# A change to a kernel

A Trainium2 kernel in raw Bass. Each change is traced through the code before it is run; then its result is given, and at the end why.

## The inputs

From the reference program:

~~~python
kernel_name = 'mk_conv_seq_d4_conv_nhwc384_r4_cfc780'
~~~

The reference program's inputs, by name, type and shape:

~~~text
x: float32 [16, 56, 56, 96]
L0_conv_mask_matrix: float32 [1024, 1, 49, 49]
L0_conv_norm1_scale: float32 [96]
L0_conv_norm1_bias: float32 [96]
L0_conv_qkv_w: float32 [96, 288]
L0_conv_qkv_b: float32 [288]
L0_conv_rel_bias_table: float32 [169, 12]
L0_conv_proj_w: float32 [96, 96]
L0_conv_proj_b: float32 [96]
L0_conv_norm2_scale: float32 [96]
L0_conv_norm2_bias: float32 [96]
L0_conv_mlp_w1: float32 [96, 384]
L0_conv_mlp_b1: float32 [384]
L0_conv_mlp_w2: float32 [384, 96]
L0_conv_mlp_b2: float32 [96]
L1_conv_norm1_w: float32 [96]
L1_conv_norm1_b: float32 [96]
L1_conv_qkv_w: float32 [96, 288]
L1_conv_qkv_b: float32 [288]
L1_conv_rel_bias_table: float32 [169, 12]
L1_conv_proj_w: float32 [96, 96]
L1_conv_proj_b: float32 [96]
L1_conv_norm2_w: float32 [96]
L1_conv_norm2_b: float32 [96]
L1_conv_mlp_w1: float32 [96, 384]
L1_conv_mlp_b1: float32 [384]
L1_conv_mlp_w2: float32 [384, 96]
L1_conv_mlp_b2: float32 [96]
L2_conv_norm1_w: float32 [96]
L2_conv_norm1_b: float32 [96]
L2_conv_qkv_w: float32 [288, 96]
L2_conv_qkv_b: float32 [288]
L2_conv_rel_bias_table: float32 [169, 12]
L2_conv_proj_w: float32 [96, 96]
L2_conv_proj_b: float32 [96]
L2_conv_norm2_w: float32 [96]
L2_conv_norm2_b: float32 [96]
L2_conv_fc1_w: float32 [384, 96]
L2_conv_fc1_b: float32 [384]
L2_conv_fc2_w: float32 [96, 384]
L2_conv_fc2_b: float32 [96]
L3_conv_ln1_g: float32 [96]
L3_conv_ln1_b: float32 [96]
L3_conv_qkv_w: float32 [96, 288]
L3_conv_qkv_b: float32 [288]
L3_conv_proj_w: float32 [96, 96]
L3_conv_proj_b: float32 [96]
L3_conv_rpb_table: float32 [169, 4]
L3_conv_ln2_g: float32 [96]
L3_conv_ln2_b: float32 [96]
L3_conv_fc1_w: float32 [96, 384]
L3_conv_fc1_b: float32 [384]
L3_conv_ln3_g: float32 [384]
L3_conv_ln3_b: float32 [384]
L3_conv_fc2_w: float32 [384, 96]
L3_conv_fc2_b: float32 [96]
~~~

## The kernel

This version passes the check below. Parts that the changes do not touch are left out, as marked.

~~~python
import numpy as np
import concourse.bass as bass
from concourse import mybir
from contextlib import ExitStack
F32 = mybir.dt.float32
ALU = mybir.AluOpType
ACT = mybir.ActivationFunctionType
AX = mybir.AxisListType
B, H, W, C = 16, 56, 56, 96
WS, SHIFT = 7, 3
N = WS * WS
NWR = H // WS
PAIRS_IMG = NWR * NWR // 2
ROW2 = 64
TOK = ROW2 + WS * WS
PAIR = 2 * N
IMGS = 4
GROUPS = B // IMGS
NP = IMGS * PAIRS_IMG
QUAD = 4
NQ = NP // QUAD
HID = 4 * C
HC = HID // 128
LAYERS = 4
EPS = 1e-5
HEADS = [12, 12, 12, 4]
KEYROW = 4 * N
TABLE = 2 * WS - 1
P = 128
# ... lines 30 to 44 left out
class Unit:
    def __init__(self, index, count, offset=0, pairs=0, pair_count=None):
        self.base, self.count, self.offset = index, count, offset
        self.pairs, self.pair_count = pairs, pair_count
        self.static = isinstance(index, int)
    def __add__(self, d):
        return Unit(self.base, self.count, self.offset + d, self.pairs, self.pair_count)
    def __sub__(self, d):
        return self + -d
    def pair(self, d):
        return Unit(self.pairs, self.pair_count, self.offset * QUAD + d)
    @property
    def index(self):
        return self.base + self.offset
    @property
    def done(self):
        return self.count + self.offset + 1
def constants():
# ... lines 63 to 84 left out
def build(nc, d, x_in, out):
    ctx = ExitStack()
    with ctx:
        def sb(name, shape):
            return ctx.enter_context(nc.sbuf_tensor(name, shape, F32))
        def sem(name):
            return ctx.enter_context(nc.semaphore(name))
        x = sb("x", [PAIR, 2 * NP, C])
        mask0 = sb("mask0", [TOK, 2, QUAD, N])
        mv = sb("mv", [PAIR, NP, 2])
        rstd = sb("rstd", [PAIR, NP])
        vpe = sb("vpe", [PAIR, NP])
        neghalf = sb("neghalf", [PAIR, QUAD])
        eps = sb("eps", [PAIR, QUAD])
        bst = sb("bst", [PAIR, 2, QUAD, 6])
        agg = sb("agg", [PAIR, 2, QUAD, 2])
        isum = sb("isum", [PAIR, IMGS])
        imean = sb("imean", [PAIR, IMGS])
        ident = sb("ident", [P, P])
        kmask = sb("kmask", [C, 2, 4])
        vmask = sb("vmask", [2 * N, 64])
        vones = sb("vones", [2 * N, 2])
# ... lines 107 to 114 left out
        bias = [sb(f"bias{l}", [P, 1 if l == 0 else 4, HEADS[l] * N]) for l in range(LAYERS)]
        xn = sb("xn", [PAIR, QUAD, C])
        hT = sb("hT", [C + 1, QUAD, 2, 2, N])
        QT = sb("QT", [C, 2, QUAD, PAIR])
        room = sb("room", [P, 2 * QUAD * 2 * KEYROW])
        S = sb("S", [TOK, 2, 12 * N])
        mx = sb("mx", [TOK, 2, 12])
        PT = sb("PT", [PAIR, 2, 6, 2, N])
        Vroom = sb("Vroom", [PAIR, 2 * QUAD * 2 * 108])
        rec = sb("rec", [TOK, QUAD * 12])
        Ot = sb("Ot", [TOK, QUAD, C])
        OT = sb("OT", [C + 1, QUAD, PAIR])
# ... lines 127 to 129 left out
        G = sb("G", [P, 2, HC, QUAD * PAIR])
# ... lines 131 to 135 left out
        Vbd = Vroom[:, :].rearrange("p (s j w t n) -> p s j w t n", s=2, j=QUAD, w=2, t=6)
        Vbd3 = Vroom[:, 0:2 * QUAD * 2 * 100].rearrange("p (s j w t n) -> p s j w t n", s=2, j=QUAD, w=2, t=2)
        mask4 = G[:, 0, 0, 0:4 * N].rearrange("p (a b) -> p a b", a=4)
        ps = ctx.enter_context(nc.psum_tensor("ps", [P, 8, 512], F32))
# ... lines 140 to 148 left out
        s_fin = sem("group_finished")
        a_xn, a_t1, a_ht, a_v0, a_v0e, a_k, a_ke, a_q, a_qe, a_v2, a_v2e = (sem(n) for n in (
            "xn_ready", "xnT_done", "hT_ready", "v_first_done", "v_first_ready", "k_done", "k_ready",
            "q_done", "q_ready", "v_second_done", "v_second_ready"))
        a_mb, a_sc, a_bi, a_mx, a_sub, a_exp, a_pt, a_pte = (sem(n) for n in (
            "bias_masked", "scores_done", "biased", "max_ready", "sub_ready", "exp_ready", "PT_done", "PT_ready"))
        a_pv, a_rec, a_o, a_ot, a_ote, a_y, a_res = (sem(n) for n in (
            "pv_done", "recip_ready", "o_ready", "OT_done", "OT_ready", "y_done", "residual_done"))
        s_mask = [sem("mask_even_loaded"), sem("mask_odd_loaded")]
        s_ones = sem("output_pads_set")
        s_stand = sem("waits_held")
        (x_bn, x_agg, x_mv), (a_bn, a_agg, a_mv), (m_bn, m_agg, m_mv) = (
            [sem(f"{when}_{what}") for what in ("bn_stats_done", "bn_aggr_done", "mean_var_kept")]
            for when in ("load", "attention", "mlp"))
        s_chain = sem("norm_chain")
        s_nm = sem("norm_mean_ready")
        s_avg = sem("average_done")
        s_pow = sem("image_rstd_ready")
        s_ve = sem("token_var_eps_ready")
        s_rstd = sem("token_rstd_ready")
        m_xn, m_c2, m_t, m_h, m_w1, m_g, m_w2, m_res = (sem(n) for n in (
            "mlp_xn_ready", "mlp_bias_added", "mlp_xnT_done", "mlp_hT_ready", "mlp_w1_done",
            "mlp_gelu_ready", "mlp_w2_done", "mlp_residual_done"))
        l_w1, l_g, l_bn, l_mv, l_vp, l_pow, l_n, l_t, l_e = (sem(n) for n in (
            "ln3_w1_done", "ln3_gelu_ready", "ln3_bn_done", "ln3_mean_var", "ln3_var_eps", "ln3_rstd",
            "ln3_normed", "ln3_T_done", "ln3_T_ready"))
        block = ctx.enter_context(nc.Block())
        Sps = ps[0:TOK, 0:3, 0:KEYROW]
        PTps = ps[0:PAIR, 3:5, 0:3 * P].rearrange("p b (g q) -> p b g q", q=ROW2)
        O_BANK, Z_BANK, X_BANK = 5, 6, 7
# ... lines 179 to 183 left out
        LAYER_WAITS = LAYERS * NP
        LAYER_QUADS = LAYERS * NQ
        RSTD_PHASES = 2 * LAYERS - 2
        def quad_steps(eng, base, body, full=4):
            skew, unroll = 2, 2
            pbase = base * QUAD if isinstance(base, int) else eng.snap(base * QUAD)
            for i in range(-skew, full):
                body(Unit(0, base, i, 0, pbase), i, lambda d: 0 <= i + d < NQ)
            with eng.Fori(full, NQ - skew - unroll + 1, unroll) as r:
                n = eng.snap(base + r)
                r4 = eng.snap(r * QUAD)
                n4 = eng.snap(pbase + r4)
                nc.disable_value_cache = False
                for j in range(unroll):
                    body(Unit(r, n, j, r4, n4), j, lambda d: True)
                nc.disable_value_cache = True
            for i in range(NQ - skew, NQ + skew + 1):
                body(Unit(0, base, i, 0, pbase), i, lambda d: 0 <= i + d < NQ)
        def outputs_of(nh):
            width = 2 * (C // nh) + 2
            return ps[0:TOK, O_BANK, 0:QUAD * width * nh // 2].rearrange("p (j b n) -> p j b n", j=QUAD, n=width)
        def stand(eng):
            eng.sem_inc(s_stand, 1)
        def waits(eng):
            def wait(s, p):
                if not (p.static and p.index < 0):
                    eng.wait_ge(s, p.done)
            return wait
        def runs():
            A = NWR
# ... lines 214 to 242 left out
        def mask_quad(sp, g, q, slot):
            for w in range(2):
                src = bass.AP(d["L0_conv_mask_matrix"].tensor,
                              (g * NP + q * QUAD) * (2 * N * N) + w * N * N,
                              [[N, N], [2 * N * N, QUAD], [1, N]])
                sp.dma_start(mask0[ROW2 * w:ROW2 * w + N, slot, :, :], src).then_inc(s_mask[slot], 16)
        def mask_stream(sp, g):
            with sp.Fori(2, NQ, 2) as q:
                for j in range(2):
                    sp.wait_ge(a_mb, g * NP + q * QUAD + (j - 1) * QUAD)
                    mask_quad(sp, g, q + j, j)
        TOK_DMAS = len(list(runs()))
        LOADS = TOK_DMAS
        n_const = [0]
        def stage(l):
            return room[:, 12 * N * l:12 * N * l + HEADS[l] * N]
        def load_bias(eng, l, loaded):
            nh = HEADS[l]
            for r in range(WS):
                staged = stage(l)[WS * r:WS * (r + 1), :].rearrange("p (h a b) -> p h a b", h=nh, a=WS)
                for rk in range(WS):
                    src = bass.AP(d[names(l)["table"]].tensor, (r + rk) * TABLE,
                                  [[1, WS], [TABLE * TABLE, nh], [1, WS]])
                    eng.dma_start(staged[:, :, rk, :], src).then_inc(loaded, 16)
        @block.sync
        def _(sp):
            def load(dst, src):
                sp.dma_start(dst, src).then_inc(s_const, 16)
                n_const[0] += 16
# ... lines 272 to 279 left out
                def row(name):
                    return d[k[name]].rearrange("(a n) -> a n", a=1)
                def col(name):
                    return d[k[name]].rearrange("(n a) -> n a", a=1)
# ... lines 284 to 302 left out
            with sp.Fori(1, GROUPS) as g:
                tokens(sp, g, False, s_x)
                sp.wait_ge(a_mb, g * NP)
                for q in range(2):
                    mask_quad(sp, g, q, q)
# ... lines 308 to 321 left out
        def _(pool):
# ... lines 323 to 335 left out
            for l in range(LAYERS):
                pool.dma_start(stage(l)[ROW2:ROW2 + N, :], stage(l)[0:N, :]).then_inc(s_bsec, 16)
            with pool.Fori(0, GROUPS) as g:
                xb = pool.snap((g % 2) * NP, min_val=0, max_val=NP)
                for l in range(LAYERS):
                    base = pool.snap(g * LAYER_QUADS + l * NQ)
                    mbase = base
                    def norm(k):
                        if l == 0:
                            pool.wait_ge(s_nm, g * 2 + k + 1)
                            pool.tensor_tensor(rstd[:, 0:IMGS], vpe[:, 0:IMGS], neghalf[:, 0:IMGS],
                                               ALU.pow).then_inc(s_pow, 1)
                    def token_rstd(first, phase):
                        count = (g * RSTD_PHASES + phase) * NQ
                        count = count + first.index // QUAD if first.static else pool.snap(count + first.index // QUAD)
                        four = bass.ds(first.index, QUAD)
                        pool.tensor_tensor(rstd[:, four], mv[:, four, 1], eps[:, :], ALU.add).then_inc(s_ve, 1)
                        pool.wait_ge(s_ve, count + 1)
                        stand(pool)
                        pool.tensor_tensor(rstd[:, four], rstd[:, four], neghalf[:, :], ALU.pow).then_inc(s_rstd, 1)
                    norm(0)
                    wait = waits(pool)
                    n = HEADS[l] * N
                    def masked(quad, j, s):
                        if s == 0:
                            loaded = (g * NQ + quad.index - j % 2 + 2) * 16
                            pool.wait_ge(s_mask[j % 2], loaded if quad.static else pool.snap(loaded))
                        masks_of = mask0[:, j % 2, s, :].unsqueeze(1).to_broadcast([TOK, 12, N])
                        pool.tensor_tensor(masked_bias[:, s % 2, :, :],
                                           bias[0][0:TOK, 0, :].rearrange("p (h k) -> p h k", k=N), masks_of,
                                           ALU.add).then_inc(a_mb, 1)
                    def attend(i, j, on):
                        for s in range(QUAD):
                            if l == 0 and s < 3 and on(0):
                                masked(i, j, s + 1)
                            if l == 0 and s == 3 and on(1):
                                masked(i + 1, j + 1, 0)
                            if on(0):
                                wait(a_mx, i.pair(s))
                                v = S[:, s % 2, 0:n].rearrange("p (h k) -> p h k", k=N)
                                m = mx[:, s % 2, 0:HEADS[l]].unsqueeze(2).to_broadcast([TOK, HEADS[l], N])
                                pool.tensor_tensor(v, v, m, ALU.subtract).then_inc(a_sub, 1)
                            if s == 0 and l > 0 and on(-3):
                                wait(a_mv, i - 3)
                                token_rstd(Unit((i - 3).index * QUAD, None), 2 * l - 1)
                    quad_steps(pool, base, attend, 4)
                    norm(1)
                    mwait = waits(pool)
                    def mlp(i, j0, on):
                        s = j0 % 2
                        if on(1):
                            p = i + 1
                            mwait(m_xn, p)
                            v = x[:, bass.ds(xb + p.index * QUAD, QUAD), :]
# ... lines 390 to 394 left out
                        if l == LAYERS - 1 and on(0):
                            pool.wait_ge(l_vp, g * NQ + i.index + 1)
                            pool.tensor_tensor(r3[:, s, :], vp3[:, s, :], neghalf[:, 0:QUAD],
                                               ALU.pow).then_inc(l_pow, 1)
                    quad_steps(pool, mbase, mlp)
        @block.scalar
        def _(act):
            act.wait_ge(s_memset, 2)
            load_bias(act, 0, s_braw0)
            act.wait_ge(s_const, n_const[0])
            with act.Fori(0, GROUPS) as g:
                for l in range(LAYERS):
                    base = act.snap(g * LAYER_QUADS + l * NQ)
                    mbase = base
                    wait = waits(act)
                    nh = HEADS[l]
                    blocks = nh // 2
                    def attend(i, j, on):
                        o = (j + 1) % 2
                        kind = 0 if nh == 12 else 1
                        def key_slot(a):
                            return act.activation(
                                Kbd[:, o, :, :, a, :].rearrange("p j w n -> p (j w) n"),
                                Kps.rearrange("p (g n) -> p g n", n=N), ACT.Copy, scale=kmask[:, kind, a:a + 1])
                        for s in range(QUAD):
                            e = (s + 1) % 2
                            prior = i.pair(s - 1)
                            has_prior = on(-1) if s == 0 else on(0)
                            if has_prior:
                                wait(a_sub, prior)
                                act.activation(S[:, e, 0:nh * N], S[:, e, 0:nh * N], ACT.Exp).then_inc(a_exp, 1)
                            if s == 1 and on(1):
                                wait(a_k, i + 1)
                                key_slot(0)
                                wait(a_q, i + 1)
                                act.activation(QT[:, o, :, :].rearrange("p j n -> p (j n)"), XTps, ACT.Copy,
                                               scale=float(C // nh) ** -0.5).then_inc(a_qe, 1)
                            if s == 2 and on(1):
                                key_slot(2)
# ... lines 434 to 438 left out
                            if s == 3 and on(2):
                                wait(a_t1, i + 2)
                                act.activation(hT[0:C, :, :, :, :].rearrange("p j w a n -> p (j w) a n"),
                                               XTps.rearrange("p (g n) -> p g n", n=N).unsqueeze(2)
                                               .to_broadcast([C, 2 * QUAD, 2, N]), ACT.Identity, bias=gb[:, l, 1:2],
                                               scale=gb[:, l, 0:1]).then_inc(a_ht, 1)
                            if has_prior:
                                k = min(blocks, 3)
                                banks = blocks // k
                                wait(a_pt, prior)
                                act.activation(
                                    PT[:, e, 0:blocks, :, :].rearrange("p (b t) w n -> p b (t w) n", b=banks),
                                    PTps[:, 0:banks, 0:2 * k, 0:N], ACT.Copy).then_inc(a_pte, 1)
                            if s == 1 and on(1):
                                key_slot(1)
                            if s == 2 and on(1):
                                key_slot(3).then_inc(a_ke, 1)
                    quad_steps(act, base, attend, 4)
                    mwait = waits(act)
                    lbase = g * NQ
                    def mlp(i, j0, on):
                        s = j0 % 2
                        if on(1):
# ... lines 462 to 464 left out
                            act.activation(h4[0:C, t, :, :].rearrange("p a b -> p (a b)"),
                                           ps[0:C, t, 0:QUAD * PAIR], ACT.Identity,
                                           bias=gb[:, l, 3:4], scale=gb[:, l, 2:3]).then_inc(m_h, 1)
                        if on(0):
                            mwait(m_w1, i)
                            mwait(m_w2, i - 2)
                            func = ACT.Gelu_apprx_tanh if l == 0 else ACT.Gelu
                            act.activation(G[:, s, :, :], ps[:, 2:2 + HC, 0:QUAD * PAIR], func).then_inc(m_g, 1)
                    def mlp3(i, j0, on):
                        s = j0 % 2
                        if on(1):
                            p, t = i + 1, (s + 1) % 2
                            for j in range(QUAD):
                                act.wait_ge(l_w1, (lbase + p.index) * QUAD + j + 1)
                                if j == 0 and not (p.static and p.index < 2):
                                    act.wait_ge(l_t, lbase + p.index - 1)
                                act.activation(gl[:, t, j, :], ps[0:PAIR, 1 + j % 2, 0:HID],
                                               ACT.Gelu).then_inc(l_g, 1)
                        if on(0):
                            act.wait_ge(l_t, lbase + i.index + 1)
                            mwait(m_w2, i - 2)
                            for c in range(HC):
# ... lines 487 to 489 left out
                        if on(2):
# ... lines 491 to 493 left out
                            act.activation(h4[0:C, s, :, :].rearrange("p a b -> p (a b)"),
                                           ps[0:C, 0, 0:QUAD * PAIR], ACT.Identity,
                                           bias=gb[:, l, 3:4], scale=gb[:, l, 2:3]).then_inc(m_h, 1)
                    quad_steps(act, mbase, mlp3 if l == LAYERS - 1 else mlp)
        @block.tensor
        def _(pe):
            pe.wait_ge(s_const, n_const[0])
            with pe.Fori(0, GROUPS) as g:
                for l in range(LAYERS):
                    base = pe.snap(g * LAYER_QUADS + l * NQ)
                    mbase = base
                    wait = waits(pe)
                    nh = HEADS[l]
                    blocks = nh // 2
                    Ops = outputs_of(nh)
                    def busy(bank, times):
                        for _ in range(times):
                            pe.matmul(ps[:, bank, :], ident[:, :], w2[:, :, :, :].rearrange("p l c n -> p (l c n)")[:, 0:512], start=True, stop=True)
                    def norm0(k):
                        for n in range(2):
                            busy(0, 4)
                            pe.wait_ge(s_avg, g * 8 + 4 * k + 2 * n + 1)
                            pe.matmul(ps[0:PAIR, X_BANK, 0:IMGS], average[:, :], isum[:, :],
                                      start=True, stop=True).then_inc(s_avg, 1)
                    if l == 0:
                        norm0(0)
                    def attend(i, j, on):
                        t, o = j % 2, (j + 1) % 2
                        def project(dst, col, at):
                            return pe.matmul(dst.rearrange("p (g n) -> p g n", n=N), wqkv[:, l, col:col + C], at,
                                             start=True, stop=True)
                        def values(first):
                            for jj in range(2):
                                for w in range(2):
                                    twice = hT[:, first + jj, w, :, :].rearrange("p a n -> p (a n)")
                                    at = (2 * jj + w) * C
                                    last = pe.matmul(Vps[:, at:at + C], twice, wqkv[:, l, 2 * C:3 * C],
                                                     start=True, stop=True)
                            return last
                        tokens_of = hT[:, :, :, 0, :].rearrange("p j w n -> p (j w) n")
                        for s in range(QUAD):
# ... lines 535 to 544 left out
                                wait(a_bi, prior)
                                for k in range(3 if nh == 12 else 1):
                                    rows = slice(32 * k, 32 * (k + 1)) if nh == 12 else slice(0, C)
                                    for w in range(2):
                                        q = QT[rows, t, s, 0:ROW2] if w == 0 else QT[rows, t, s, N:PAIR]
                                        out = Sps[0:ROW2, k, :] if w == 0 else Sps[ROW2:TOK, k, :]
                                        last = pe.matmul(out, q, Kbd[rows, t, s, w, :, :].rearrange("p a n -> p (a n)"),
                                                         start=True, stop=True)
                                last.then_inc(a_sc, 1)
                            if s == 0 and on(-2):
                                wait(a_ote, i - 2)
                                for p in range(QUAD):
                                    last = pe.matmul(Yps[:, C * p:C * (p + 1)], OT[:, p, :], wp[:, l, :],
                                                     start=True, stop=True)
                                last.then_inc(a_y, 1)
                            if s == 0 and on(1):
                                wait(a_ht, i + 1)
                                values(0).then_inc(a_v0, 1)
                            if s == 1 and on(1):
                                wait(a_res, i - 2)
                                project(Kps, C, tokens_of).then_inc(a_k, 1)
                                wait(a_v0e, i + 1)
                                project(XTps, 0, tokens_of).then_inc(a_q, 1)
                            if s == 2 and on(1):
                                wait(a_qe, i + 1)
                                values(2).then_inc(a_v2, 1)
                            if s == 3 and on(-1):
                                wait(a_o, i - 1)
                                if on(1):
                                    wait(a_ke, i + 1)
# ... lines 575 to 577 left out
                            if s == 3 and on(2):
                                wait(a_xn, i + 2)
                                if on(1):
                                    wait(a_v2e, i + 1)
                                for p in range(QUAD):
                                    last = pe.transpose(XTps[:, PAIR * p:PAIR * (p + 1)], xn[:, p, :],
                                                        ident[0:PAIR, 0:PAIR])
                                last.then_inc(a_t1, 1)
                            if on(-1) if s == 0 else on(0):
                                wait(a_pte, before)
                                pe.transpose(ps[:, 3, 0:P], ident[:, :], ident[:, :])
                                wait(a_exp, prior)
                                for b in range(blocks):
                                    at = PTps[:, b // 3, 2 * (b % 3):2 * (b % 3) + 2, :]
                                    last = pe.transpose(at.rearrange("p w q -> p (w q)")[:, 0:TOK],
                                                        S[:, e, PAIR * b:PAIR * (b + 1)], ident[0:TOK, 0:TOK])
                                last.then_inc(a_pt, 1)
                            if on(-1) if s < 2 else on(0):
                                wait(a_pte, before)
                                p = (s + 2) % 4
                                if s == 2:
                                    wait(a_o, i - 1)
                                    wait(a_v0e, i)
                                if s == 0:
                                    wait(a_v2e, i - 1)
                                room_of = Vbd if nh == 12 else Vbd3
                                for b in range(blocks):
                                    for w in range(2):
                                        last = pe.matmul(Ops[ROW2 * w:ROW2 * w + N, p, b, :], PT[:, s % 2, b, w, :],
                                                         room_of[:, o if s < 2 else t, p, w, b, :],
                                                         start=True, stop=True)
                                if s == 1:
                                    last.then_inc(a_pv, 1)
                    quad_steps(pe, base, attend, 4)
                    if l == 0:
                        norm0(1)
                    mwait = waits(pe)
                    lbase = g * NQ
                    def second(p, t):
                        mwait(m_g, p)
                        mwait(m_res, p - 2)
                        for j in range(QUAD):
                            for c in range(HC):
                                last = pe.matmul(ps[0:PAIR, 6 + t, C * j:C * (j + 1)],
                                                 G[:, t, c, PAIR * j:PAIR * (j + 1)], w2[:, l, c, :],
                                                 start=(c == 0), stop=(c == HC - 1))
                        last.then_inc(m_w2, 1)
                    def first(p, t, bank):
                        mwait(m_xn, p)
                        for j in range(QUAD):
                            last = pe.transpose(ps[0:C, bank, PAIR * j:PAIR * (j + 1)], xn4[:, t, j, :], ident[0:PAIR, 0:PAIR])
                        last.then_inc(m_t, 1)
# ... lines 630 to 648 left out
                    def mlp3(i, j0, on):
                        s = j0 % 2
                        o = (s + 1) % 2
                        if on(1):
                            p = i + 1
                            mwait(m_h, p)
                            for j in range(QUAD):
                                k = (lbase + p.index) * QUAD + j
                                if not (p.static and p.index * QUAD + j < 2):
                                    pe.wait_ge(l_g, k - 1)
                                last = pe.matmul(ps[0:PAIR, 1 + j % 2, 0:HID], h4[:, o, j, :], w1[:, l, :],
                                                 start=True, stop=True).then_inc(l_w1, 1)
                            pe.wait_ge(l_w1, (lbase + p.index + 1) * QUAD)
                            pe.sem_inc(m_w1, 1)
                        if on(0):
                            pe.wait_ge(l_n, lbase + i.index + 1)
                            mwait(m_g, i - 1)
                            for j in range(QUAD):
# ... lines 667 to 677 left out
        def _(dve):
# ... lines 679 to 697 left out
            dve.wait_ge(s_tab, LAYERS)
            def stats(u, half, at, n, t, bn):
                stand(dve)
                for j in range(n):
                    last = dve.bn_stats(bst[:, t, j, :], x[:, half + (at + j), :])
                last.then_inc(bn, 1)
            def aggregate(u, n, t, bn, ag):
                dve.wait_ge(bn, u.done)
                stand(dve)
                for j in range(n):
                    last = dve.bn_aggr(agg[:, t, j, :], bst[:, t, j, :])
                last.then_inc(ag, 1)
            def keep(u, at, n, t, ag, kept):
                dve.wait_ge(ag, u.done)
                dve.tensor_copy(mv[:, bass.ds(at, n), :], agg[:, t, 0:n, :]).then_inc(kept, 1)
            def all_stats(u, half, at, n, t, bn, ag, kept):
                stats(u, half, at, n, t, bn)
                aggregate(u, n, t, bn, ag)
                keep(u, at, n, t, ag, kept)
            dve.wait_ge(s_x, 16 * LOADS)
            def load_stats(i, j, on):
                if on(0):
                    stats(i, 0, i.index * QUAD, QUAD, j % 2, x_bn)
                if on(-1):
                    aggregate(i - 1, QUAD, (j + 1) % 2, x_bn, x_agg)
                    keep(i - 1, (i - 1).index * QUAD, QUAD, (j + 1) % 2, x_agg, x_mv)
            quad_steps(dve, 0, load_stats, 2)
            with dve.Fori(0, GROUPS) as g:
                xb = dve.snap((g % 2) * NP, min_val=0, max_val=NP)
                next_xb = dve.snap(((g + 1) % 2) * NP, min_val=0, max_val=NP)
                for l in range(LAYERS):
                    base = dve.snap(g * LAYER_QUADS + l * NQ)
                    mbase = base
                    wait = waits(dve)
                    nh = HEADS[l]
                    kind = 0 if nh == 12 else 1
                    blocks = nh // 2
                    n = nh * N
                    dh = C // nh
                    def norm(k):
                        if l > 0:
                            dve.wait_ge(s_rstd, (g * RSTD_PHASES + 2 * l - 1 + k) * NQ)
                            stand(dve)
                            return
                        if k:
                            dve.wait_ge(a_mv, base + NQ)
                        else:
                            dve.wait_ge(x_mv, (g + 1) * NQ)
                        done = g * 2 + k
                        chain = g * 8 + 4 * k
                        means = mv[:, :, 0].rearrange("p (i a) -> p i a", i=IMGS)
                        dev = vpe[:, :].rearrange("p (i a) -> p i a", i=IMGS)
                        imb = imean[:, :].unsqueeze(2).to_broadcast([PAIR, IMGS, PAIRS_IMG])
                        ch = g * 12 + 6 * k
                        dve.reduce_sum(isum[:, :], means, axis=AX.X).then_inc(s_avg, 1)
                        dve.wait_ge(s_avg, chain + 2)
                        dve.tensor_copy(imean[:, :], ps[0:PAIR, X_BANK, 0:IMGS]).then_inc(s_chain, 1)
                        dve.wait_ge(s_chain, ch + 1)
                        dve.tensor_tensor(dev, means, imb, ALU.subtract).then_inc(s_chain, 1)
                        dve.wait_ge(s_chain, ch + 2)
                        dve.tensor_tensor(vpe[:, :], vpe[:, :], vpe[:, :], ALU.mult).then_inc(s_chain, 1)
                        dve.wait_ge(s_chain, ch + 3)
                        dve.tensor_tensor(vpe[:, :], vpe[:, :], mv[:, :, 1], ALU.add).then_inc(s_chain, 1)
                        dve.wait_ge(s_chain, ch + 4)
                        dve.reduce_sum(isum[:, :], dev, axis=AX.X).then_inc(s_avg, 1)
                        dve.wait_ge(s_avg, chain + 4)
                        dve.tensor_scalar(vpe[:, 0:IMGS], ps[0:PAIR, X_BANK, 0:IMGS], EPS, None, ALU.add).then_inc(s_nm, 1)
                        dve.tensor_copy(means, imb).then_inc(s_chain, 1)
                        dve.wait_ge(s_pow, done + 1)
                        dve.tensor_copy(dev, rstd[:, 0:IMGS].unsqueeze(2).to_broadcast([PAIR, IMGS, PAIRS_IMG])
                                        ).then_inc(s_chain, 1)
                        dve.wait_ge(s_chain, ch + 6)
                        stand(dve)
                    scale = vpe if l == 0 else rstd
                    def normed(dst, p):
                        return dve.tensor_scalar(dst, x[:, xb + p, :], mv[:, p, 0:1], scale[:, bass.ds(p, 1)],
                                                 ALU.subtract, ALU.mult)
                    norm(0)
                    Ops = outputs_of(nh)
                    if l in (0, 3):
                        ones = Vbd if nh == 12 else Vbd3
                        dve.tensor_copy(ones[:, :, :, :, :, 2 * dh:2 * dh + 2].rearrange("p s j w t n -> p (s j w t) n"),
# ... lines 780 to 783 left out
                    def attend(i, j, on):
                        t, o = j % 2, (j + 1) % 2
                        def values(first):
                            return dve.tensor_tensor(
                                vb[:, o, first:first + 2, :, :, 0:2 * dh].rearrange("p j w t n -> p (j w t) n"),
                                Vps.rearrange("p (t n) -> p t n", n=2 * dh),
                                vm.unsqueeze(1).to_broadcast([PAIR, 4 * blocks, 2 * dh]), ALU.mult)
                        if l > 0 and on(0):
                            low = 2 * ((i.index % NWR + 1) // NWR)
                            if not i.static:
                                low = dve.snap(low, min_val=0, max_val=2)
                        for s in range(QUAD):
                            e = s % 2
                            if s == 2 and on(-1):
                                wait(a_pv, i - 1)
                                dve.reciprocal(rec[:, 0:QUAD * nh].rearrange("p (t a) -> p t a", a=2),
                                               Ops[:, :, :, 2 * dh:2 * dh + 2].rearrange("p j t a -> p (j t) a")
                                               ).then_inc(a_rec, 1)
                                wait(a_rec, i - 1)
                                dve.tensor_tensor(
                                    Ot[:, :, :].rearrange("p j (t a n) -> p (j t) a n", t=blocks, a=2),
                                    Ops[:, :, :, 0:2 * dh].rearrange("p j t (a n) -> p (j t) a n", a=2),
                                    rec[:, 0:QUAD * nh].rearrange("p (t a) -> p t a", a=2).unsqueeze(3)
                                    .to_broadcast([TOK, QUAD * blocks, 2, dh]), ALU.mult).then_inc(a_o, 1)
                            if on(0):
                                u = i.pair(s)
                                if l == 0:
                                    b = masked_bias[:, e, :, :].rearrange("p h k -> p (h k)")
                                    dve.wait_ge(a_mb, g * NP + u.index + 1)
                                    if not i.static:
                                        stand(dve)
                                else:
                                    b = bias[l][0:TOK, bass.ds(low, 2), :][:, s // 3, :]
                                dst, scores = S[:, e, 0:n], Sps[:, 0, :]
                                if nh == 12:
                                    b, dst, scores = (b.rearrange("p (g n) -> p g n", g=3),
                                                      dst.rearrange("p (g n) -> p g n", g=3), Sps)
                                wait(a_sc, u)
                                dve.tensor_tensor(dst, scores, b, ALU.add).then_inc(a_bi, 1)
                                wait(a_bi, u)
                                dve.reduce_max(mx[:, e, 0:nh], S[:, e, 0:n].rearrange("p (h k) -> p h k", k=N),
                                               axis=AX.X).then_inc(a_mx, 1)
                            if s == 0 and on(-2):
                                wait(a_y, i - 2)
                                v = x[:, bass.ds(xb + (i - 2).index * QUAD, QUAD), :]
                                dve.tensor_tensor(v, Yps.rearrange("p (a c) -> p a c", c=C), v,
                                                  ALU.add).then_inc(a_res, 1)
                            if s == 0 and on(1):
                                wait(a_v0, i + 1)
                                values(0).then_inc(a_v0e, 1)
                            if s == 1 and on(2):
                                if on(1):
                                    wait(a_t1, i + 1)
                                for p in range(QUAD):
                                    last = normed(xn[:, p, :], (i + 2).index * QUAD + p)
                                last.then_inc(a_xn, 1)
                            if s == 2 and on(1):
                                wait(a_v2, i + 1)
                                values(2).then_inc(a_v2e, 1)
                            if s == 3 and on(-2):
                                wait(a_res, i - 2)
                                all_stats(i - 2, xb, (i - 2).index * QUAD, QUAD, t, a_bn, a_agg, a_mv)
                    quad_steps(dve, base, attend, 4)
                    norm(1)
                    mwait = waits(dve)
                    lbase = dve.snap(g * NQ)
                    last_layer = l == LAYERS - 1
                    if last_layer:
                        dve.wait_ge(s_next, g + 1)
                        stand(dve)
                    next_count = dve.snap((g + 1) * NQ)
                    def mlp(i, j0, on):
# ... lines 856 to 869 left out
                        if last_layer and on(1):
# ... lines 871 to 880 left out
                            dve.wait_ge(l_mv, lbase + p.index + 1)
                            dve.tensor_scalar(vp3[:, o, :], mv3[:, o, :, 1], EPS, None, ALU.add).then_inc(l_vp, 1)
                        if last_layer and on(0):
                            u = Unit(0, next_count, i.index) if i.static else Unit(
# ... lines 885 to 896 left out
                    quad_steps(dve, mbase, mlp)
                dve.wait_ge(m_res, (g + 1) * (LAYERS * NQ))
                for s in (m_bn, m_agg, m_mv):
                    dve.sem_inc(s, NQ)
                dve.sem_inc(s_fin, 1)
_CONST = constants()
def kernel(**inputs):
# ... lines 904 to 907 left out
    def give(name, a):
        a = np.ascontiguousarray(a)
        arrays[name + "_dram"] = a
        d[name] = nc.dram_tensor(name + "_dram", a.shape, mybir.dt.from_np(a.dtype), kind="ExternalInput").ap()
# ... lines 912 to 921 left out
    out = nc.dram_tensor("out_0_dram", (B, H, W, C), F32, kind="ExternalOutput").ap()
# ... lines 923 to 926 left out
~~~

## The check

Each version is built for the chip and then run in the instruction-level simulator with its race detector on. The run must end, and the outputs must be finite and agree with the reference within bounds. A version can fail by a data race, a semaphore race, a deadlock, NaN or inf, wrong values, a read of memory that it has not written, or a refusal by the build. The simulator fills memory that was never written with NaN and refuses most reads of bytes that still belong to an earlier tile. The race detector takes semaphore waits and drains, with what follows from them, as order. Queue order serves between TensorE's matmuls and transposes, except in the row-tile case below; on another engine it does not order a compute instruction's write after an earlier compute instruction's read, whatever the distance. It also counts as data races, when nothing orders them, two engines on one PSUM bank and 32-partition quadrant, reads included; two matmuls from different row tiles of one tiling mode into one bank and quadrant; and two Pool instructions in which different Q7 cores both read or both write the same 16 partitions, the cores being counted from each operand's start partition. A wait on an engine's compute instruction covers its earlier compute instructions. Most reads of SBUF or PSUM bytes last written under another tensor's name are refused, padding included.

## Change 1, to the kernel above

~~~diff
--- before.py
+++ after.py
@@ -94,6 +94,7 @@
         mv = sb("mv", [PAIR, NP, 2])
         rstd = sb("rstd", [PAIR, NP])
         vpe = sb("vpe", [PAIR, NP])
+        nmr = sb("nmr", [PAIR, NP])
         neghalf = sb("neghalf", [PAIR, QUAD])
         eps = sb("eps", [PAIR, QUAD])
         bst = sb("bst", [PAIR, 2, QUAD, 6])
@@ -155,6 +156,7 @@
         a_pv, a_rec, a_o, a_ot, a_ote, a_y, a_res = (sem(n) for n in (
             "pv_done", "recip_ready", "o_ready", "OT_done", "OT_ready", "y_done", "residual_done"))
         s_mask = [sem("mask_even_loaded"), sem("mask_odd_loaded")]
+        a_xc = sem("xn_centred")
         s_ones = sem("output_pads_set")
         s_stand = sem("waits_held")
         (x_bn, x_agg, x_mv), (a_bn, a_agg, a_mv), (m_bn, m_agg, m_mv) = (
@@ -164,6 +166,7 @@
         s_nm = sem("norm_mean_ready")
         s_avg = sem("average_done")
         s_pow = sem("image_rstd_ready")
+        s_nmr = sem("image_shift_ready")
         s_ve = sem("token_var_eps_ready")
         s_rstd = sem("token_rstd_ready")
         m_xn, m_c2, m_t, m_h, m_w1, m_g, m_w2, m_res = (sem(n) for n in (
@@ -375,9 +378,32 @@
                                 v = S[:, s % 2, 0:n].rearrange("p (h k) -> p h k", k=N)
                                 m = mx[:, s % 2, 0:HEADS[l]].unsqueeze(2).to_broadcast([TOK, HEADS[l], N])
                                 pool.tensor_tensor(v, v, m, ALU.subtract).then_inc(a_sub, 1)
-                            if s == 0 and l > 0 and on(-3):
-                                wait(a_mv, i - 3)
-                                token_rstd(Unit((i - 3).index * QUAD, None), 2 * l - 1)
+                            if s == 0 and on(-3):
+                                done = i - 3
+                                wait(a_agg, done)
+                                stand(pool)
+                                pool.tensor_copy(mv[:, bass.ds(done.index * QUAD, QUAD), :],
+                                                 agg[:, (j + 1) % 2, :, :]).then_inc(a_mv, 1)
+                                if l > 0:
+                                    wait(a_mv, done)
+                                    token_rstd(Unit(done.index * QUAD, None), 2 * l - 1)
+                            if s == 1 and l > 0 and on(2):
+                                ahead = i + 2
+                                four = bass.ds(ahead.index * QUAD, QUAD)
+                                known = (g * RSTD_PHASES + 2 * l - 2) * NQ + ahead.index + 1
+                                pool.wait_ge(s_rstd, known if i.static else pool.snap(known))
+                                if on(1):
+                                    wait(a_t1, i + 1)
+                                pool.tensor_tensor(xn[:, :, :], x[:, bass.ds(xb + ahead.index * QUAD, QUAD), :],
+                                                   mv[:, four, 0:1].to_broadcast([PAIR, QUAD, C]),
+                                                   ALU.subtract).then_inc(a_xc, 1)
+                            if s == 2 and l > 0 and on(2):
+                                wait(a_xc, i + 2)
+                                pool.tensor_tensor(xn[:, :, :], xn[:, :, :],
+                                                   rstd[:, bass.ds((i + 2).index * QUAD, QUAD)].unsqueeze(2)
+                                                   .to_broadcast([PAIR, QUAD, C]), ALU.mult).then_inc(a_xn, 1)
+                    if l == 0:
+                        pool.sem_inc(a_xc, NQ)
                     quad_steps(pool, base, attend, 4)
                     norm(1)
                     mwait = waits(pool)
@@ -403,6 +429,7 @@
             load_bias(act, 0, s_braw0)
             act.wait_ge(s_const, n_const[0])
             with act.Fori(0, GROUPS) as g:
+                xb = act.snap((g % 2) * NP, min_val=0, max_val=NP)
                 for l in range(LAYERS):
                     base = act.snap(g * LAYER_QUADS + l * NQ)
                     mbase = base
@@ -417,6 +444,16 @@
                                 Kbd[:, o, :, :, a, :].rearrange("p j w n -> p (j w) n"),
                                 Kps.rearrange("p (g n) -> p g n", n=N), ACT.Copy, scale=kmask[:, kind, a:a + 1])
                         for s in range(QUAD):
+                            if l == 0 and s == 0 and on(2):
+                                ahead = i + 2
+                                act.wait_ge(s_nmr, g + 1)
+                                if not i.static:
+                                    stand(act)
+                                if on(1):
+                                    wait(a_t1, i + 1)
+                                at = bass.ds(ahead.index * QUAD, 1)
+                                act.activation(xn[:, :, :], x[:, bass.ds(xb + ahead.index * QUAD, QUAD), :],
+                                               ACT.Identity, bias=nmr[:, at], scale=vpe[:, at]).then_inc(a_xn, 1)
                             e = (s + 1) % 2
                             prior = i.pair(s - 1)
                             has_prior = on(-1) if s == 0 else on(0)
@@ -551,6 +588,22 @@
                                         last = pe.matmul(out, q, Kbd[rows, t, s, w, :, :].rearrange("p a n -> p (a n)"),
                                                          start=True, stop=True)
                                 last.then_inc(a_sc, 1)
+                            if on(-1) if s < 2 else on(0):
+                                wait(a_pte, before)
+                                p = (s + 2) % 4
+                                if s == 2:
+                                    wait(a_o, i - 1)
+                                    wait(a_v0e, i)
+                                if s == 0:
+                                    wait(a_v2e, i - 1)
+                                room_of = Vbd if nh == 12 else Vbd3
+                                for b in range(blocks):
+                                    for w in range(2):
+                                        last = pe.matmul(Ops[ROW2 * w:ROW2 * w + N, p, b, :], PT[:, s % 2, b, w, :],
+                                                         room_of[:, o if s < 2 else t, p, w, b, :],
+                                                         start=True, stop=True)
+                                if s == 1:
+                                    last.then_inc(a_pv, 1)
                             if s == 0 and on(-2):
                                 wait(a_ote, i - 2)
                                 for p in range(QUAD):
@@ -592,22 +645,6 @@
                                     last = pe.transpose(at.rearrange("p w q -> p (w q)")[:, 0:TOK],
                                                         S[:, e, PAIR * b:PAIR * (b + 1)], ident[0:TOK, 0:TOK])
                                 last.then_inc(a_pt, 1)
-                            if on(-1) if s < 2 else on(0):
-                                wait(a_pte, before)
-                                p = (s + 2) % 4
-                                if s == 2:
-                                    wait(a_o, i - 1)
-                                    wait(a_v0e, i)
-                                if s == 0:
-                                    wait(a_v2e, i - 1)
-                                room_of = Vbd if nh == 12 else Vbd3
-                                for b in range(blocks):
-                                    for w in range(2):
-                                        last = pe.matmul(Ops[ROW2 * w:ROW2 * w + N, p, b, :], PT[:, s % 2, b, w, :],
-                                                         room_of[:, o if s < 2 else t, p, w, b, :],
-                                                         start=True, stop=True)
-                                if s == 1:
-                                    last.then_inc(a_pv, 1)
                     quad_steps(pe, base, attend, 4)
                     if l == 0:
                         norm0(1)
@@ -736,8 +773,9 @@
                     dh = C // nh
                     def norm(k):
                         if l > 0:
-                            dve.wait_ge(s_rstd, (g * RSTD_PHASES + 2 * l - 1 + k) * NQ)
-                            stand(dve)
+                            if k:
+                                dve.wait_ge(s_rstd, (g * RSTD_PHASES + 2 * l) * NQ)
+                                stand(dve)
                             return
                         if k:
                             dve.wait_ge(a_mv, base + NQ)
@@ -767,6 +805,9 @@
                         dve.tensor_copy(dev, rstd[:, 0:IMGS].unsqueeze(2).to_broadcast([PAIR, IMGS, PAIRS_IMG])
                                         ).then_inc(s_chain, 1)
                         dve.wait_ge(s_chain, ch + 6)
+                        if k == 0:
+                            dve.scalar_tensor_tensor(nmr[:, :], mv[:, :, 0], -1.0, vpe[:, :], ALU.mult,
+                                                     ALU.mult).then_inc(s_nmr, 1)
                         stand(dve)
                     scale = vpe if l == 0 else rstd
                     def normed(dst, p):
@@ -794,17 +835,6 @@
                                 low = dve.snap(low, min_val=0, max_val=2)
                         for s in range(QUAD):
                             e = s % 2
-                            if s == 2 and on(-1):
-                                wait(a_pv, i - 1)
-                                dve.reciprocal(rec[:, 0:QUAD * nh].rearrange("p (t a) -> p t a", a=2),
-                                               Ops[:, :, :, 2 * dh:2 * dh + 2].rearrange("p j t a -> p (j t) a")
-                                               ).then_inc(a_rec, 1)
-                                wait(a_rec, i - 1)
-                                dve.tensor_tensor(
-                                    Ot[:, :, :].rearrange("p j (t a n) -> p (j t) a n", t=blocks, a=2),
-                                    Ops[:, :, :, 0:2 * dh].rearrange("p j t (a n) -> p (j t) a n", a=2),
-                                    rec[:, 0:QUAD * nh].rearrange("p (t a) -> p t a", a=2).unsqueeze(3)
-                                    .to_broadcast([TOK, QUAD * blocks, 2, dh]), ALU.mult).then_inc(a_o, 1)
                             if on(0):
                                 u = i.pair(s)
                                 if l == 0:
@@ -823,6 +853,17 @@
                                 wait(a_bi, u)
                                 dve.reduce_max(mx[:, e, 0:nh], S[:, e, 0:n].rearrange("p (h k) -> p h k", k=N),
                                                axis=AX.X).then_inc(a_mx, 1)
+                            if s == 1 and on(-1):
+                                wait(a_pv, i - 1)
+                                dve.reciprocal(rec[:, 0:QUAD * nh].rearrange("p (t a) -> p t a", a=2),
+                                               Ops[:, :, :, 2 * dh:2 * dh + 2].rearrange("p j t a -> p (j t) a")
+                                               ).then_inc(a_rec, 1)
+                                wait(a_rec, i - 1)
+                                dve.tensor_tensor(
+                                    Ot[:, :, :].rearrange("p j (t a n) -> p (j t) a n", t=blocks, a=2),
+                                    Ops[:, :, :, 0:2 * dh].rearrange("p j t (a n) -> p (j t) a n", a=2),
+                                    rec[:, 0:QUAD * nh].rearrange("p (t a) -> p t a", a=2).unsqueeze(3)
+                                    .to_broadcast([TOK, QUAD * blocks, 2, dh]), ALU.mult).then_inc(a_o, 1)
                             if s == 0 and on(-2):
                                 wait(a_y, i - 2)
                                 v = x[:, bass.ds(xb + (i - 2).index * QUAD, QUAD), :]
@@ -831,18 +872,15 @@
                             if s == 0 and on(1):
                                 wait(a_v0, i + 1)
                                 values(0).then_inc(a_v0e, 1)
-                            if s == 1 and on(2):
-                                if on(1):
-                                    wait(a_t1, i + 1)
-                                for p in range(QUAD):
-                                    last = normed(xn[:, p, :], (i + 2).index * QUAD + p)
-                                last.then_inc(a_xn, 1)
                             if s == 2 and on(1):
                                 wait(a_v2, i + 1)
                                 values(2).then_inc(a_v2e, 1)
                             if s == 3 and on(-2):
                                 wait(a_res, i - 2)
-                                all_stats(i - 2, xb, (i - 2).index * QUAD, QUAD, t, a_bn, a_agg, a_mv)
+                                if not (i.static and i.index < 4):
+                                    wait(a_mv, i - 4)
+                                stats(i - 2, xb, (i - 2).index * QUAD, QUAD, t, a_bn)
+                                aggregate(i - 2, QUAD, t, a_bn, a_agg)
                     quad_steps(dve, base, attend, 4)
                     norm(1)
                     mwait = waits(dve)
~~~

### Trace

**1. The diff, hunk by hunk.**
- SBUF `nmr` [98,128] is added, 512 bytes per partition.
- Semaphores `a_xc` and `s_nmr` are added.
- Pool now copies `agg` to `mv` and increments `a_mv`. For l > 0 it also builds `xn` in two steps (`a_xc`, then `a_xn`), and for l = 0 it adds NQ to `a_xc`.
- ACT gets an `xb` snap and, for l = 0, builds `xn` from `x`, `nmr` and `vpe` (`a_xn`).
- PE: the PV block (bank 5, `a_pv`) moves to just after the scores.
- DVE `norm`: the k = 0 wait for l > 0 goes, and `nmr` is written.
- DVE `attend`: reciprocal and `Ot` move from s = 2 to s = 1 after the max, the `xn` block goes, and `keep` becomes a wait on `a_mv`.

**2. Loop ranges.** NWR = 8, PAIRS_IMG = 32, NP = 128, NQ = 32. Static trips are -2..3 and 30..34, and dynamic trips are 4..29 with even `r`. So `i + 2` reaches 31 and `i - 3` starts at 1 in the dynamic part. The highest `x` row is 128 + 124 + 3 = 255 of 256. Parity of `j` equals parity of `i` everywhere.

**3. Do the `agg` slots match?** DVE at trip i, s = 3 writes slot `t` = i%2 for quad i-2. Pool at trip i, s = 0 reads `agg[:, (j + 1) % 2, :, :]` for quad i-3, which DVE wrote at trip i-1 in slot (i-1)%2, the same slot. For quad 0, DVE writes at trip 2 (slot 0) and Pool reads at trip 3 (slot 0). `wait(a_agg, done)` asks base + 1, which is DVE's first increment of the layer. Quad 31 is written at trip 33 and read at trip 34, where `on(-3)` still holds.

**4. Can DVE overwrite `agg` under Pool?** At trip 4 it writes slot 0 again after `wait(a_mv, i - 4)`, quad 0, incremented by Pool's copy. Trips 2 and 3 reuse slots from before the layer. Pool's last reads (quads 30, 31) are covered by `dve.wait_ge(a_mv, base + NQ)` for l = 0, and for l > 0 by the kept k = 1 wait: phase 2l-1 ends at (6g + 2l)·32, exactly the value waited for. The mlp's use of `agg` therefore follows them.

**5. `mv` and `rstd` on Pool for l > 0.** `known` = (6g + 2l - 2)·32 + ahead + 1. The mlp of layer l-1 must supply phase 2l-2, because the old DVE wait demanded (6g + 2l - 1)·32 before layer l. That producer is partly in left-out Pool lines. Its increments are Pool's own and precede this layer in its program, so a larger present value causes no ambiguity. Could the new copy into `mv[done]` beat an earlier read of that quad? That read incremented `a_xc`, and Pool waited on it at s = 2 five trips earlier. `rstd[done]` was read by the multiply that gave `a_xn`. PE waited on that before `a_t1`, and Pool waited on `a_t1` for a later quad. After the copy, `wait(a_mv, done)` stands before `token_rstd`, so its add reads landed data.

**6. In-place `xn` on Pool.** Subtract, `wait(a_xc, i + 2)`, multiply. All operands start at partition 0, so each core keeps its own partitions. The Trainium skill says consecutive Pool instructions are no barrier between cores; here a semaphore wait separates them anyway. Counts: `pool.sem_inc(a_xc, NQ)` in layer 0 takes it to 128g + 32, and layer 1 waits for 128g + 33, which only its first subtract supplies. The early sequencer increment is safe, since every subtract of the previous group was already waited for.

**7. `a_xn` has two producers. Can they mix?** ACT gives 32 in layer 0, Pool 96 in layers 1 to 3. Pool's first in layer 1 follows the whole attention and mlp of layer 0 through the `m_mv`-fed phases. ACT's first in the next group follows `act.wait_ge(s_nmr, g + 1)`, which DVE reaches only after `m_res` for the group. The two sets of increments are ordered, and the same chains protect `xn` on trip -2, where no `a_t1` wait is issued.

**8. The ACT expression.** `nmr` = (mean · -1) · `vpe`. Within k = 0, `means` is chain increment 5 and `dev` is 6, and `dve.wait_ge(s_chain, ch + 6)` precedes the instruction. Each SBUF input starts at partition 0. Identity then yields x·r - mean·r. One column serves four pairs because 32 pairs make an image and a quad never crosses an image. Scale and bias as [98,1] pointers are ordinary ACTIVATE operands by the Trainium skill's ScalarE page. `x` of the group was loaded before DVE's stats, hence before `s_nmr`. `norm(1)` rewrites `vpe` only after `a_mv` reaches base + 32, which lies behind all 32 `xn` reads.

**9. PE's moved PV block.** `before` and `prior` are defined in left-out lines; `prior` is already used by the scores, and `before` by the unchanged transpose block. The only other left-out lines before its first use sit inside an s = 3 branch, so the moved use has it defined. At s = 1 PV finishes pair 3 of quad i-1 and increments `a_pv`. At s = 2 it starts pair 0 of quad i after `wait(a_o, i - 1)`. DVE reads bank 5 between those two, so bank 5 stays exclusive. `PT`: ACT rewrites a slot only after `a_pt` of step s, issued after the PV of step s-1 that read it. The PV of step s reads the opposite slot. Scores use row tiles in banks 0 to 2, and PV uses bank 5.

**10. `Vroom`.** DVE's `values(0)` at s = 0 writes jj 0 and 1 of slot `o`, read by PV at trip i-1, s = 2 and 3. `a_v0` comes later on PE. `values(2)` writes jj 2 and 3, read by PV at s = 0 and 1, and waits on `a_v2`, issued at s = 2. Both close.

**11. Is there a cycle at step 1?** PE s = 1: scores need `a_bi(i,0)`. PV needs `a_pte(i-1,3)`, from ACT s = 0, which needs `a_pt` from PE s = 0 and, for l = 0, `a_t1(i+1)` from PE trip i-1. DVE s = 1 waits `a_sc(i,1)` and then `a_pv(i-1)`, both now issued before K is projected. PE's K needs `a_res(i-2)` and its Q needs `a_v0e(i+1)`, both DVE s = 0. At PE s = 2 PV waits `a_pte(i,0)`: ACT s = 1 needs `a_k` and `a_q`, issued at PE s = 1. No loop.

**12. Cycle through Pool.** Pool s = 2 gives `a_xn(i+2)` after `a_mx(i,2)`; PE asks for it at s = 3, after scores(i,2). Pool's `a_t1(i+1)` at s = 1 comes from PE trip i-1. DVE trip i, s = 3 waits for Pool's trip i-1, s = 0. Every edge points backward.

**13. Removed DVE waits.** The dropped `a_t1` wait guarded only DVE's own `xn` write. The dropped k = 0 `s_rstd` wait guarded its reads of `rstd` and `mv`, now Pool's. `Ot` is rewritten at s = 1 after `a_sc(i,1)`, which follows PE's OT transposes of trip i-1, s = 3.

**14. Space.** Growth is 512 bytes; several tensors are declared in left-out lines, so the total cannot be formed.

**15. Weighing.** No fault was found. The riskiest new access is Pool's read of `agg` against DVE's rewrite, closed by `wait(a_mv, i - 4)`. Next is the shared `a_xn`, closed by `s_nmr` and the `s_rstd` phases. What remains is SBUF room and register use in unseen lines. The forecast is that the version should pass.

Verdict before the run: it passes the check (chance of passing: 82 in 100).

### Result

The version passed the check. It also gave the right result on a Trainium2 chip.

## Why change 1 passed

A near version deadlocked:

~~~text
DeadlockException: Deadlock detected!
simulate(): machine quiescent with 24 timeline(s) still parked — deadlock:
  Core 0: PL waits for an instruction of its own.
  The program has branches, so an instruction said to be still to come may never run.
  Core 0: PL is stuck at I-11292 (TensorTensor, kernel.py:401
~~~

From that version to this one:

~~~diff
--- before.py
+++ after.py
@@ -382,4 +382,5 @@
                                 done = i - 3
                                 wait(a_agg, done)
+                                stand(pool)
                                 pool.tensor_copy(mv[:, bass.ds(done.index * QUAD, QUAD), :],
                                                  agg[:, (j + 1) % 2, :, :]).then_inc(a_mv, 1)
@@ -402,4 +403,6 @@
                                                    rstd[:, bass.ds((i + 2).index * QUAD, QUAD)].unsqueeze(2)
                                                    .to_broadcast([PAIR, QUAD, C]), ALU.mult).then_inc(a_xn, 1)
+                    if l == 0:
+                        pool.sem_inc(a_xc, NQ)
                     quad_steps(pool, base, attend, 4)
                     norm(1)
~~~

The change is easiest to break at the new count on `a_xc`. Pool increments it only for l > 0, yet `wait(a_xc, i + 2)` uses `base = g * LAYER_QUADS + l * NQ`, which counts layer 0 as well. In group 0, layer 1, the first multiply waits for 32 + 0 + 1 = 33, while only one subtract has been issued on that same queue. `pool.sem_inc(a_xc, NQ)` under `if l == 0` supplies the missing 32, so the subtract brings the count to 33. Each group then adds 32 + 3·32 = 128, which equals LAYER_QUADS, and the later groups stay aligned.

The near version lacked that line. Its message says "PL waits for an instruction of its own" and names I-11292, a TensorTensor. The message points at line 401. The second hunk starts at line 402 of the near version, with the `rstd` operand of the multiply, so line 401 opens that multiply, behind `wait(a_xc, i + 2)`. The subtracts that could raise the count stand behind it on Pool's queue. The deciding rule comes from the code and the message: a wait must not ask for more increments than can arrive before it.

Semaphore waits also order the other reuse: `wait(a_mv, i - 4)` for `agg`, and `wait(a_xc, i + 2)` between the two Pool writes of `xn`.

The trace in hindsight. The forecast was right. Step 6 decided it: it counts 128g + 32 after layer 0 and a first wait of 128g + 33 in layer 1, and the near version's hang bears this out. Steps 3, 4 and 12 close the `agg` reuse, and steps 7 and 8 the shared `a_xn`. No conclusion is false, but two reasons do not reach the last trips. In step 5, Pool issues no `a_t1` wait for quad 31, since that wait stands under `on(2)`; for `rstd` of quad 31 the order comes through `wait(a_mv, done)` and the chain behind `a_agg`. In step 13, trip 32 has no `a_sc` wait, since `on(0)` is false there; the rewrite of `Ot` is then ordered by `wait(a_pv, i - 1)`. Steps 5, 9 and 13 rested partly on left-out lines: the mlp's `s_rstd` producer, the definition of `before`, and the OT transposes. The result settles those doubts, and the doubt about SBUF room and registers in step 15. The trace did not examine `stand(pool)` before the copy; no run shows its effect alone.

To carry over. When a new semaphore is incremented in only some layers but waited on through a counter that runs over all layers, total its increments before the first wait and over one whole group, and check that the skipped layers are made up.
